# A change to a kernel

A Trainium2 kernel in Tile. Each change is traced through the code before it is run; then its result is given, and at the end why.

## The inputs

From the reference program:

~~~python
kernel_name = 'mk_adaln_d1_jaxref_r4_04c994'
~~~

The reference program's inputs, by name, type and shape:

~~~text
L0_attn_hidden_states: float32 [4, 512, 512]
L0_attn_Wq: float32 [512, 384]
L0_attn_Wk: float32 [512, 384]
L0_attn_Wv: float32 [512, 768]
L0_attn_Wa: float32 [512, 6]
L0_attn_Wb: float32 [512, 6]
L0_attn_Wg: float32 [512, 768]
L0_attn_Wo: float32 [768, 512]
L0_attn_conv_wq: float32 [384, 4]
L0_attn_conv_wk: float32 [384, 4]
L0_attn_conv_wv: float32 [768, 4]
L0_attn_A_log: float32 [6]
L0_attn_dt_bias: float32 [6]
L0_attn_norm_weight: float32 [128]
L0_ffn_w_gate: float32 [2048, 512]
L0_ffn_w_up: float32 [2048, 512]
L0_ffn_w_down: float32 [512, 2048]
L0_c: float32 [4, 512]
L0_wmod: float32 [512, 3072]
~~~

## The kernel

This version passes the check below.

~~~python
from contextlib import ExitStack
import concourse.bass as bass
import concourse.tile as tile
from concourse import mybir
from concourse.masks import make_identity
from concourse._compat import with_exitstack
F32 = mybir.dt.float32
AF = mybir.ActivationFunctionType
ALU = mybir.AluOpType
AX = mybir.AxisListType
PSUM = bass.MemoryType.PSUM
DRAM = bass.MemoryType.DRAM
P = 128
B, T, D = 4, 512, 512
H, DK, DV = 6, 64, 128
FF = 2048
NT = T // P
C = 64
NC = T // C
S = 32
KD = D // P
NP = H // 2
NF = FF // P
NQ = 4
TAPS = 4
EPS = 1e-5
G_FLOOR = -1000.0
FAR = -30000.0
NEVER = -3.0e38
LATER = 4000
@with_exitstack
def adaln_block(
    ctx: ExitStack,
    tc: tile.TileContext,
    x: bass.AP,
    w_q: bass.AP,
    w_k: bass.AP,
    w_v: bass.AP,
    w_ab: bass.AP,
    w_g: bass.AP,
    w_o: bass.AP,
    conv_q: bass.AP,
    conv_k: bass.AP,
    conv_v: bass.AP,
    a_log: bass.AP,
    dt_bias: bass.AP,
    norm_weight: bass.AP,
    w_gate_t: bass.AP,
    w_up_t: bass.AP,
    w_down_t: bass.AP,
    c_t: bass.AP,
    w_mod: bass.AP,
    out: bass.AP,
):
    nc = tc.nc
    vec, act, pool, pe, sp = nc.vector, nc.scalar, nc.gpsimd, nc.tensor, nc.sync
    const = ctx.enter_context(tc.tile_pool(name="const", bufs=1))
    stat = ctx.enter_context(tc.tile_pool(name="stat", bufs=1))
    w1 = ctx.enter_context(tc.tile_pool(name="w1", bufs=1))
    stage_b = ExitStack()
    w2 = stage_b.enter_context(tc.tile_pool(name="w2", bufs=2, side="right"))
    dr = ctx.enter_context(tc.tile_pool(name="dr", bufs=1, space=DRAM))
    ps = ctx.enter_context(tc.tile_pool(name="ps", bufs=2, space=PSUM))
    stage_a = ExitStack()
    pa_ = stage_a.enter_context(tc.tile_pool(name="pa", bufs=2))
    def bank(tag, n, name):
        return ps.tile([P, 512], F32, tag=tag, bufs=n, name=name)
    def fill(name):
        return bank("fill", 3, name)
    scratch = ps.tile([P, 2, 2, 256], F32, tag="prep", bufs=1, name="scratch")
    turn = [0]
    def prep(n):
        turn[0] ^= 1
        return scratch[:, :, turn[0], :n]
    def seq(name):
        return bank("seq", 3, name)
    kd, qd, vd, sd, gd, xmid = ([] for _ in range(6))
    for b in range(B):
        kd.append(dr.tile([P, NP, T], F32, name=f"kd{b}"))
        qd.append(dr.tile([P, NP, T], F32, name=f"qd{b}"))
        vd.append(dr.tile([NT, P, H, DV], F32, name=f"vd{b}"))
        sd.append(dr.tile([NT, DV, H, P], F32, name=f"sd{b}"))
        gd.append(dr.tile([2, 2, H, NT, C + 1], F32, name=f"gd{b}"))
        xmid.append(dr.tile([T, D], F32, name=f"xmid{b}"))
    wsum = [dr.tile([NF // 2, P, 7, 2, P], F32, name=f"wsum{i}") for i in range(2)]
    gate_d = dr.tile([2, B, D], F32, name="gate_d")
    sc_t = const.tile([P, KD, S], F32, name="sc_t")
    pool.memset(sc_t, 0.0)
    c_in = const.tile([P, KD, B], F32, name="c_in")
    sp.dma_start(c_in, c_t.rearrange("(k p) b -> p k b", p=P))
    ident = const.tile([P, P], F32, name="ident")
    make_identity(nc, ident)
    fold = const.tile([P, S], F32, name="fold")
    pool.tensor_add(fold, ident[:, :S], ident[:, S : 2 * S])
    for k in range(2, P // S):
        pool.tensor_add(fold, fold, ident[:, k * S : (k + 1) * S])
    eps = const.tile([P, 1], F32, name="eps")
    pool.memset(eps, EPS)
    mod_t = const.tile([P, 4, KD, B], F32, name="mod_t")
    MOD = {0: 0, 1: 1, 3: 2, 4: 3}
    sel = const.tile([P, 2], F32, name="sel")
    pool.memset(sel, 0.0)
    pool.memset(sel[0:DK, 0:1], 1.0)
    pool.memset(sel[DK:P, 1:2], 1.0)
    upto = const.tile([P, P], F32, name="upto")
    pool.memset(upto, 0.0)
    pool.memset(upto[0:C, 0:C], 1.0)
    pool.memset(upto[C:P, C:P], 1.0)
    pool.affine_select(
        out=upto, in_=upto, pattern=[[1, P]], compare_op=ALU.is_ge, fill=0.0, base=0,
        channel_multiplier=-1,
    )
    far = const.tile([H, NT, 1], F32, name="far")
    pool.memset(far, FAR)
    start = const.tile([P, 2, NT, C + 1], F32, name="start")
    pool.memset(start, NEVER)
    for par in range(2):
        v = start[par * C : (par + 1) * C].rearrange("p u c i -> p (u c) i")[:, :, 1:]
        pool.memset(v, 0.0)
        pool.affine_select(
            out=v, in_=v, pattern=[[0, 2 * NT], [1, C]], compare_op=ALU.is_equal, fill=NEVER,
            base=0, channel_multiplier=-1,
        )
    sc, y8, nk, eq = [], [], [], []
    for b in range(B):
        sc.append(const.tile([P, H, NT], F32, name=f"sc{b}"))
        y8.append(const.tile([P, H, NC], F32, name=f"y8_{b}"))
        nk.append(const.tile([P, H, NT], F32, name=f"nk{b}"))
        eq.append(const.tile([P, H, NT], F32, name=f"eq{b}"))
        pool.memset(y8[b], 0.0)
    warm = const.tile([P, 1], F32, name="warm")
    act.activation(warm, eps, AF.Silu)
    act.activation(sc_t[:, :, :B], c_in, AF.Silu)
    last, steps = [], []
    def between(i):
        if i % 2 and steps:
            steps.pop(0)()
    def after(t):
        pool.tensor_copy(t, last[0][:1, :1])
    def modulation_load(j):
        early = j < 2
        wm = pa_.tile([P, KD, D], F32, tag="ht" if early else "wm", bufs=3 if early else 1, name=f"wm{j}")
        if not early:
            after(wm[:1, 0, :1])
        (act if early else sp).dma_start(
            wm, w_mod[:, j * D : (j + 1) * D].rearrange("(k p) f -> p k f", p=P)
        )
        return j, wm
    def modulation(j, wm):
        pm = fill(f"pm{j}")
        for k in range(KD):
            pe.matmul(pm[k * S : (k + 1) * S, :], sc_t[:, k, :], wm[:, k, :], start=True, stop=True)
        part = pa_.tile([P, D], F32, tag="acc", bufs=4, name=f"part{j}")
        vec.tensor_copy(part, pm)
        if j in MOD:
            pt = fill(f"pmt{j}")[:, : KD * B].rearrange("p (t b) -> p t b", b=B)
            for t in range(KD):
                pe.matmul(pt[:, t, :], part[:, t * P : (t + 1) * P], fold[:, :B], start=True, stop=True)
            vec.tensor_scalar_add(mod_t[:, MOD[j]], pt, 1.0 if j in (1, 4) else 0.0)
            return
        pg = fill(f"pmg{j}")[:B, :]
        pe.matmul(pg, fold[:, :B], part, start=True, stop=True)
        val = pa_.tile([P, D], F32, tag="acc", bufs=4, name=f"val{j}")[:B]
        vec.tensor_copy(val, pg)
        mag = pa_.tile([P, D], F32, tag="acc", bufs=4, name=f"mag{j}")[:B]
        vec.scalar_tensor_tensor(mag, val, -1.0, val, ALU.mult, ALU.max)
        vec.tensor_scalar(val, val, 0.0, 2.0, ALU.is_ge, ALU.mult)
        vec.tensor_scalar_add(val, val, -1.0)
        vec.scalar_tensor_tensor(mag, mag, 0.25, val, ALU.max, ALU.mult)
        pool.dma_start(gate_d[j // 3], mag)
    def weight(src, col, nm):
        t = pa_.tile([P, KD, P], F32, tag="w", bufs=4, name=f"w{nm}")
        sp.dma_start(t, src[:, col * P : (col + 1) * P].rearrange("(k p) f -> p k f", p=P))
        return t
    def load_x(b):
        ts = []
        if b == 2:
            room = w1.tile([P, NT, D], F32, tag="hf", bufs=2, name=f"xt{b}")
        for c in range(NT):
            if b == 2:
                t = room[:, c, :]
            else:
                t = pa_.tile([P, D], F32, tag="xt", bufs=4, name=f"xt{b}_{c}")
            (act if b else sp).dma_start(t, x[b, c * P : (c + 1) * P, :])
            ts.append(t)
        return ts
    for j in (1, 0):
        modulation(*modulation_load(j))
    first_w = weight(w_k, 0, "k0_0")
    xts = load_x(0)
    wab = const.tile([P, KD, S], F32, name="wab")
    pool.memset(wab, 0.0)
    sp.dma_start(wab[:, :, : 2 * H], w_ab.rearrange("(k p) f -> p k f", p=P))
    cw = {}
    for nm, src, n in (("k", conv_k, NP), ("q", conv_q, NP), ("v", conv_v, H)):
        cw[nm] = const.tile([P, n, TAPS], F32, name=f"conv_{nm}")
        sp.dma_start(cw[nm], src.rearrange("(n p) i -> p n i", p=P))
    neg_a = const.tile([P, H], F32, name="neg_a")
    sp.dma_start(neg_a, a_log.partition_broadcast(P))
    act.activation(neg_a, neg_a, AF.Exp)
    pool.tensor_scalar(neg_a, neg_a, -1.0, None, ALU.mult)
    dtb = const.tile([P, H], F32, name="dtb")
    sp.dma_start(dtb, dt_bias.partition_broadcast(P))
    nw = const.tile([P, 1], F32, name="nw")
    sp.dma_start(nw, norm_weight.rearrange("(p o) -> p o", o=1))
    for t in gd:
        for a in range(2):
            sp.dma_start(t[a, 0, :, :, 0:1], far)
    kc, qc, lm1, t11, t22, xs = ([] for _ in range(6))
    for i in range(2):
        kc.append(stat.tile([P, NP, 3, C], F32, name=f"kc{i}"))
        qc.append(stat.tile([P, NP, 3, C], F32, name=f"qc{i}"))
        for t in (kc[i], qc[i]):
            for lo in (0, C):
                pool.tensor_copy(
                    t[lo : lo + C, :, 1, :],
                    ident[lo : lo + C, None, lo : lo + C].broadcast_to([C, NP, C]),
                )
        lm1.append(stat.tile([P, H, 2, C], F32, name=f"lm1_{i}"))
        t11.append(stat.tile([P, H, S], F32, name=f"t11_{i}"))
        t22.append(stat.tile([P, H, S], F32, name=f"t22_{i}"))
        for t in (lm1[i], t11[i], t22[i]):
            pool.memset(t, 0.0)
        t = stat.tile([P, H, C], F32, name=f"xs{i}")
        pool.memset(t, 0.0)
        for par in range(2):
            rows = slice(par * C + S, par * C + C)
            pool.tensor_copy(t[rows, :, S:], ident[rows, None, rows].broadcast_to([S, H, S]))
        xs.append(t)
    def statistics(pool_, xt, mv):
        st = pool_.tile([P, vec.BN_STATS_DIM], F32, tag="st", bufs=2, name="st")
        vec.bn_stats(st, xt)
        vec.bn_aggr(mv, st)
    def normed_t(b, xts):
        ht = pa_.tile([P, KD, T], F32, tag="ht", bufs=3, name=f"ht{b}")
        mv = pa_.tile([P, NT, vec.BN_AGGR_DIM], F32, tag="mv", name=f"mv{b}")
        rstd = pa_.tile([P, NT], F32, tag="rstd", name=f"rstd{b}")
        for c in range(NT):
            statistics(pa_, xts[c], mv[:, c, :])
        act.activation(rstd, mv[:, :, 1], AF.Sqrt, bias=eps)
        vec.reciprocal(rstd, rstd)
        for c in range(NT):
            vec.tensor_scalar(
                xts[c], xts[c], mv[:, c, 0:1], rstd[:, c : c + 1], ALU.subtract, ALU.mult
            )
        for k in range(KD):
            pt = fill(f"pxt{b}_{k}")
            for c in range(NT):
                pe.transpose(pt[:, c * P : (c + 1) * P], xts[c][:, k * P : (k + 1) * P], ident)
            act.activation(
                ht[:, k, :], pt, AF.Identity,
                bias=mod_t[:, 0, k, b : b + 1], scale=mod_t[:, 1, k, b : b + 1],
            )
        return ht
    def decays(bs, hts):
        m = len(bs)
        n = f"{bs[0]}"
        pab = (seq if bs == [0] else fill)(f"pab{n}")
        if m == 1:
            rows = P
            for k in range(KD):
                pe.matmul(
                    pab[k * S : (k + 1) * S, :], wab[:, k, :], hts[bs[0]][:, k, :],
                    start=True, stop=True,
                )
        else:
            rows = m * S
            for k in range(KD):
                for i, b in enumerate(bs):
                    pe.matmul(
                        pab[i * S : (i + 1) * S, :], wab[:, k, :], hts[b][:, k, :],
                        start=(k == 0), stop=(k == KD - 1),
                    )
        ab = pa_.tile([P, T], F32, tag="acc", bufs=4, name=f"ab{n}")[:rows]
        act.copy(ab, pab[:rows])
        pat = (seq if bs == [0] else fill)(f"pat{n}")
        for c in range(NT):
            pe.matmul(
                pat[:, c * P : c * P + m * S], ab[:, c * P : (c + 1) * P],
                fold if m == 1 else ident[:rows, :rows], start=True, stop=True,
            )
        pv = pat.rearrange("p (c b h) -> p b c h", b=P // S, h=S)[:, :m]
        def small(nm):
            return pa_.tile([P, 3, H, NT], F32, tag=nm, bufs=1, name=f"{nm}{n}")[:, :m]
        z, e, t, t2, beta = (small(i) for i in ("z", "e", "t", "t2", "beta"))
        s = e
        gy = pa_.tile([P, 3, 2, H, NT], F32, tag="gy", bufs=1, name=f"gy{n}")[:, :m]
        for i in range(m):
            vec.tensor_tensor(
                z[:, i], pv[:, i, :, 0:H].rearrange("p c h -> p h c"),
                dtb[:, :, None].broadcast_to([P, H, NT]), ALU.add,
            )
        act.activation(beta, pv[:, :, :, H : 2 * H].rearrange("p b c h -> p b h c"), AF.Exp, scale=-1.0)
        flat = [v.rearrange("p b h c -> p (b h c)") for v in (z, e, t, t2, s, beta)]
        fz, fe, ft, ft2, fs, fb = flat
        vec.tensor_scalar_add(fb, fb, 1.0)
        vec.reciprocal(fb, fb)
        vec.scalar_tensor_tensor(fe, fz, -1.0, fz, ALU.mult, ALU.max)
        act.activation(fe, fe, AF.Exp, scale=-1.0)
        vec.tensor_scalar_add(ft, fe, 2.0)
        vec.reciprocal(ft, ft)
        vec.tensor_mul(ft, ft, fe)
        vec.tensor_mul(ft2, ft, ft)
        vec.tensor_scalar_mul(fs, ft2, 1.0 / 17.0)
        for q in (15.0, 13.0, 11.0, 9.0, 7.0, 5.0, 3.0):
            vec.scalar_tensor_tensor(fs, fs, 1.0 / q, ft2, ALU.add, ALU.mult)
        vec.scalar_tensor_tensor(fs, fs, 1.0, ft, ALU.add, ALU.mult)
        vec.tensor_scalar_max(fz, fz, 0.0)
        vec.scalar_tensor_tensor(fs, fs, 2.0, fz, ALU.mult, ALU.add)
        g, y = gy[:, :, 0], gy[:, :, 1]
        for i in range(m):
            vec.tensor_tensor(
                g[:, i], s[:, i], neg_a[:, :, None].broadcast_to([P, H, NT]), ALU.mult
            )
            vec.tensor_scalar_max(g[:, i], g[:, i], G_FLOOR)
        return beta, lambda: stored(bs, m, n, gy, g, y)
    def stored(bs, m, n, gy, g, y):
        pd = (seq if bs == [0] else fill)(f"pd{n}")
        hc = H * NT
        for i in range(m):
            pe.matmul(
                pd[:, i * hc : (i + 1) * hc], upto, g[:, i].rearrange("p h c -> p (h c)"),
                start=True, stop=True,
            )
        act.activation(
            y.rearrange("p b h c -> p b (h c)"), pd[:, : m * hc].rearrange("p (b c) -> p b c", b=m),
            AF.Exp,
        )
        for i, b in enumerate(bs):
            for par in range(2):
                r = slice(par * C, (par + 1) * C)
                pool.tensor_copy(y8[b][r, :, par::2], y[r, i])
            pgt = (seq if bs == [0] else fill)(f"pgt{b}")
            pe.transpose(pgt[: 2 * hc, :P], gy[:, i].rearrange("p a h c -> p (a h c)"), ident)
            gyt = pa_.tile([P, T], F32, tag="acc", bufs=4, name=f"gyt{b}")[: 2 * hc, :P]
            act.copy(gyt, pgt[: 2 * hc, :P])
            act.dma_start(
                gd[b].rearrange("a g h c i -> (g h c) a i")[:, :, 1:],
                gyt.rearrange("p (a i) -> p a i", a=2),
            )
    tails, pending = [], []
    def lagging(tail=None, lag=2):
        if tail is not None:
            tails.append(tail)
        while len(tails) > (lag if tail is not None else 0):
            tails.pop(0)()
    def projected(w, ht, nm):
        pp = fill(f"pp_{nm}")
        for k in range(KD):
            pe.matmul(pp, w[:, k, :], ht[:, k, :], start=(k == 0), stop=(k == KD - 1))
        return pp
    def conv_silu(w, taps, col, ht, nm):
        pp = projected(w, ht, nm)
        acc = pa_.tile([P, T], F32, tag="acc", bufs=4, name=f"acc_{nm}")
        last[:] = [acc]
        act.activation(acc, pp, AF.Copy, scale=taps[:, col, TAPS - 1 : TAPS])
        for i in range(1, TAPS):
            vec.scalar_tensor_tensor(
                acc[:, i:], pp[:, : T - i], taps[:, col, TAPS - 1 - i : TAPS - i], acc[:, i:],
                ALU.mult, ALU.add,
            )
        act.activation(acc, acc, AF.Silu)
        return acc
    def squares(t, dst, p, scale, nm):
        sq = pa_.tile([P, T], F32, tag="sq", bufs=1, name=f"sq_{nm}")
        act.activation(sq, t, AF.Square)
        pn = fill(f"pn_{nm}")
        pv = pn[:, : NT * 2].rearrange("p (c u) -> p c u", u=2)
        for c in range(NT):
            for par in range(2):
                ts = slice(c * P + par * C, c * P + (par + 1) * C)
                pe.matmul(pv[par * C : (par + 1) * C, c, :], sq[:, ts], sel, start=True, stop=True)
        vec.tensor_scalar(
            dst[:, 2 * p : 2 * p + 2, :], pv.rearrange("p c u -> p u c"), scale, None, ALU.mult
        )
    def keys(bs, hts):
        if bs == [0]:
            betas, store = decays(bs, hts)
        sk = {}
        for i, b in enumerate(bs):
            sk[b] = pa_.tile([P, H, NT], F32, tag=f"sk{i}", bufs=1, name=f"sk{b}")
        for p in range(NP):
            w = first_w if bs == [0] and p == 0 else weight(w_k, p, f"k{bs[0]}_{p}")
            for b in bs:
                n = f"k{b}_{p}"
                kt = conv_silu(w, cw["k"], p, hts[b], n)
                act.dma_start(kd[b][:, p, :], kt)
                lagging(lambda a=(kt, sk[b], p, 1.0, n): squares(*a))
            if p == 1 and bs != [0]:
                betas, store = decays(bs, hts)
            if p == (1 if bs == [0] else 2):
                store()
        def scalars():
            for i, b in enumerate(bs):
                act.activation(nk[b], sk[b], AF.Sqrt)
                pool.tensor_scalar(nk[b], nk[b], -1.0, None, ALU.mult)
                vec.reciprocal(sc[b], sk[b])
                vec.scalar_tensor_tensor(sc[b], sc[b], -1.0, betas[:, i], ALU.mult, ALU.mult)
        lagging(scalars)
    def queries(bs, hts):
        for p in range(NP):
            w = weight(w_q, p, f"q{bs[0]}_{p}")
            for b in bs:
                n = f"q{b}_{p}"
                qt = conv_silu(w, cw["q"], p, hts[b], n)
                act.dma_start(qd[b][:, p, :], qt)
                lagging(lambda a=(qt, eq[b], p, float(DK) * EPS, n): squares(*a))
    def values(bs, hts):
        for h in range(H):
            w = weight(w_v, h, f"v{bs[0]}_{h}")
            for b in bs:
                vt = conv_silu(w, cw["v"], h, hts[b], f"v{b}_{h}")
                lagging(lambda a=(b, h, vt): by_token(*a))
                between(h)
    def by_token(b, h, vt):
        pvt = fill(f"pvt{b}_{h}")
        for c in range(NT):
            pe.transpose(pvt[:, c * P : (c + 1) * P], vt[:, c * P : (c + 1) * P], ident)
        v = pa_.tile([P, NT, DV], F32, tag="v", bufs=2, name=f"v{b}_{h}")
        vec.tensor_tensor(
            v, pvt.rearrange("p (c v) -> p c v", c=NT),
            nk[b][:, h, :, None].broadcast_to([P, NT, DV]), ALU.mult,
        )
        sp.dma_start(vd[b][:, :, h, :].rearrange("c p v -> p c v"), v)
    def gates(bs, hts):
        for h in range(H):
            w = weight(w_g, h, f"g{bs[0]}_{h}")
            for b in bs:
                pg = projected(w, hts[b], f"g{b}_{h}")
                sg = pa_.tile([P, T], F32, tag="acc", bufs=4, name=f"sg{b}_{h}")
                act.activation(sg, pg, AF.Silu)
                act.dma_start(
                    sd[b][:, :, h, :].rearrange("c v i -> v c i"), sg.rearrange("p (c i) -> p c i", c=NT)
                )
                if tails:
                    tails.pop(0)()
                between(h)
    ex, at, td, ttd, hf = {}, {}, {}, {}, {}
    def triangles(b):
        n = H * NT * 4
        ad = dr.tile([n, S, S], F32, tag="ad", bufs=2, name=f"ad{b}")
        ec = w2.tile([P, H, NT, C + 1], F32, tag="ec", bufs=1, name=f"ec{b}")
        for par in range(2):
            sp.dma_start(
                ec[par * C : (par + 1) * C].rearrange("p h c i -> p (h c i)"),
                gd[b][par, 0].rearrange("h c i -> (h c i)").partition_broadcast(C),
            )
        kp = w1.tile([P, NP, T], F32, tag="kp", bufs=1, name=f"kp{b}")
        sp.dma_start(kp, kd[b])
        for p in range(NP):
            hs = slice(2 * p, 2 * p + 2)
            ef = ec[:, hs].rearrange("p u c i -> p (u c i)")
            vec.tensor_tensor_scan(
                ef, ef, start.rearrange("p u c i -> p (u c i)"), FAR, ALU.add, ALU.max
            )
            act.activation(ef, ef, AF.Exp)
        for p in range(NP):
            hs = slice(2 * p, 2 * p + 2)
            pool.tensor_tensor(
                ec[:, hs, :, 1:], ec[:, hs, :, 1:],
                sc[b][:, hs, :, None].broadcast_to([P, 2, NT, C]), ALU.mult,
            )
        e = w2.tile([P, 2, H, NT, C], F32, tag="ex", bufs=1, name=f"ex{b}")
        ex[b] = e
        for par in range(2):
            tok = slice(par * C, (par + 1) * C)
            sp.dma_start(
                e[(1 - par) * C : (2 - par) * C, par].rearrange("p h c i -> p (h c) i"),
                gd[b][par, 1].rearrange("h c i -> (h c) i")[:, 1:].partition_broadcast(C),
            )
            sp.dma_start(
                e[tok, par].rearrange("p h c i -> p (h c) i"),
                ec[tok, :, :, 1:].rearrange("p h c i -> p (h c) i"),
            )
        a = w2.tile([P, H, NT, C], F32, tag="at", bufs=1, name=f"at{b}")
        at[b] = a
        for p in range(NP):
            hs = slice(2 * p, 2 * p + 2)
            pv = prep(NT * C).rearrange("p u (c i) -> p u c i", i=C)
            for c in range(NT):
                for par in range(2):
                    ts = slice(c * P + par * C, c * P + (par + 1) * C)
                    for u in range(2):
                        us = slice(u * C, (u + 1) * C)
                        pe.matmul(
                            pv[par * C : (par + 1) * C, u, c, :], kp[us, p, ts], kp[us, p, ts],
                            start=True, stop=True,
                        )
            vec.tensor_tensor(a[:, hs], pv, ec[:, hs, :, 1:], ALU.mult)
        for r in range(4):
            rows = slice(r * S, (r + 1) * S)
            sp.dma_start(
                ad.rearrange("(g r) j i -> r j g i", r=4)[r],
                a[rows, :, :, (r % 2) * S : (r % 2 + 1) * S].rearrange("p h c i -> p (h c) i"),
            )
        pm = w1.tile([n, S, S], F32, tag="pm", name=f"pm_{b}")
        sp.dma_start(pm, ad)
        t = w1.tile([n, S, S], F32, tag="ti", name=f"ti_{b}")
        tmp = w1.tile([n, S * S // 4], F32, tag="tip", name=f"tip_{b}")
        vec.tensor_copy(t, pm.rearrange("p j i -> p i j"))
        vec.memset(t.rearrange("p i j -> p (i j)")[:, :: S + 1], 1.0)
        with tc.high_priority(-LATER if b else 0):
            for j in range(1, S - 1):
                m = S - 1 - j
                v = tmp[:, : m * j].rearrange("p (i c) -> p i c", c=j)
                vec.tensor_tensor(
                    v, pm[:, j, j + 1 :, None].broadcast_to([n, m, j]),
                    t[:, j : j + 1, :j].broadcast_to([n, m, j]), ALU.mult,
                )
                vec.tensor_add(t[:, j + 1 :, :j], t[:, j + 1 :, :j], v)
        vec.tensor_copy(pm, t.rearrange("p i c -> p c i"))
        td[b] = dr.tile([n, S, S], F32, tag="td", bufs=2, name=f"td{b}")
        ttd[b] = dr.tile([n, S, S], F32, tag="ttd", bufs=2, name=f"ttd{b}")
        sp.dma_start(td[b], t)
        sp.dma_start(ttd[b], pm)
    def operands(b, c):
        n = f"{b}_{c}"
        i = (b * NT + c) % 2
        r = w2.tile([P, 2, H, DV], F32, tag="r", bufs=2, name=f"r{n}")
        for par in range(2):
            rows = slice(par * C, (par + 1) * C)
            sp.dma_start(r[rows, par], vd[b][c, rows])
        if c == 0:
            pool.memset(r[C:P, 0], 0.0)
        for par in range(2):
            ts = slice(c * P + par * C, c * P + (par + 1) * C)
            sp.dma_start(kc[i][:, :, 2 * par, :], kd[b][:, :, ts])
            sp.dma_start(qc[i][:, :, 2 * par, :], qd[b][:, :, ts])
        l = w2.tile([P, H, 4, C], F32, tag="l", bufs=2, name=f"l{n}")
        yk = w2.tile([P, H, 2, C], F32, tag="yk", bufs=1, name=f"yk{n}")
        for p in range(NP):
            pv = prep(4 * C).rearrange("p u (s i) -> p u s i", i=C)
            for par in range(2):
                for u in range(2):
                    us = slice(u * C, (u + 1) * C)
                    pe.matmul(
                        pv[:, u, 2 * par : 2 * par + 2, :], kc[i][us, p, par : par + 2, :],
                        qc[i][us, p, par : par + 2, :], start=True, stop=True,
                    )
            hs = slice(2 * p, 2 * p + 2)
            e = ex[b][:, :, hs, c, :].rearrange("p a h i -> p h a i")
            vec.tensor_tensor(l[:, hs, 1:3, :], pv[:, :, 0:4:3, :], e, ALU.mult)
            vec.tensor_tensor(
                l[:, hs, 0:4:3, :], pv[:, :, 1:3, :],
                e[:, :, :, C - 1 : C].broadcast_to([P, 2, 2, C]), ALU.mult,
            )
            vec.tensor_tensor(
                yk[:, hs], pv[:, :, 1:3, :],
                y8[b][:, hs, 2 * c : 2 * c + 2, None].broadcast_to([P, 2, 2, C]), ALU.mult,
            )
        it = lm1[i]
        tb, ttb = (t[b].rearrange("(h c r) i j -> c r i h j", c=NT, r=4)[c] for t in (td, ttd))
        for par in range(2):
            r0 = par * C
            sp.dma_start(t11[i][r0 : r0 + S], tb[2 * par])
            sp.dma_start(t22[i][r0 + S : r0 + C], ttb[2 * par + 1])
            sp.dma_start(it[r0 : r0 + S, :, par, :S], ttb[2 * par])
        halves = [slice(0, C), slice(C, P)]
        px = prep(H * S).rearrange("p a (h i) -> p a h i", i=S)
        for h in range(H):
            for par, hv in enumerate(halves):
                pe.matmul(
                    px[hv, par, h], at[b][hv, h, c], t11[i][hv, h], start=True, stop=True
                )
        for par, hv in enumerate(halves):
            act.copy(xs[i][hv, :, :S], px[hv, par])
        pxt = prep(H * S).rearrange("p a (h i) -> p a h i", i=S)
        for h in range(H):
            for par, hv in enumerate(halves):
                pe.matmul(pxt[hv, par, h], xs[i][hv, h], t22[i][hv, h], start=True, stop=True)
        for par, hv in enumerate(halves):
            act.copy(it[hv, :, par, S:], pxt[hv, par])
        for hs in (slice(0, 3), slice(3, 6)):
            pw = prep(3 * C).rearrange("p a (h i) -> p a h i", i=C)
            for h in range(3):
                for par, hv in enumerate(halves):
                    pe.matmul(
                        pw[halves[1 - par], par, h], yk[hv, hs.start + h, par],
                        it[hv, hs.start + h, par], start=True, stop=True,
                    )
            vec.tensor_copy(it[C:P, hs, 0, :], pw[C:P, 0])
            act.copy(it[0:C, hs, 1, :], pw[0:C, 1])
        return dict(r=r, l=l, it=it)
    def scan(b, c, st, after):
        n = f"{b}_{c}"
        r, l, it = st["r"], st["l"], st["it"]
        o = w2.tile([P, H, DV], F32, tag="o", bufs=2, name=f"o{n}")
        for par in range(2):
            tok = slice(par * C, (par + 1) * C)
            cha = slice((1 - par) * C, (2 - par) * C)
            groups = [slice(0, 3), slice(3, 6)]
            pf = seq(f"pf{n}_{par}")[:, : 3 * DV].rearrange("p (h v) -> p h v", h=3)
            for h in range(3):
                for g in range(2):
                    pe.matmul(
                        pf[g * C : (g + 1) * C, h], it[:, 3 * g + h, par], r[:, par, 3 * g + h],
                        start=True, stop=True,
                    )
            for g, hs in enumerate(groups):
                act.copy(r[tok, par, hs], pf[g * C : (g + 1) * C])
            for hs in groups:
                pm = seq(f"pm{n}_{par}_{hs.start}")[:, : 3 * DV].rearrange("p (h v) -> p h v", h=3)
                for h in range(3):
                    pe.matmul(
                        pm[:, h], l[:, hs.start + h, 2 * par : 2 * par + 2, :],
                        r[:, par, hs.start + h], start=True, stop=True,
                    )
                nxt = r[tok, 1, hs] if par == 0 else after["r"][tok, 0, hs] if after else None
                if nxt is not None:
                    vec.tensor_copy(nxt, pm[tok])
                act.copy(o[tok, hs], pm[cha])
            if pending:
                pending.pop(0)()
        return o
    def finish(b, c, o, ga):
        n = f"{b}_{c}"
        sg = w2.tile([P, H, P], F32, tag="sg", bufs=2, name=f"sg{n}")
        sp.dma_start(sg, sd[b][c])
        xr = w2.tile([P, D], F32, tag="xr", bufs=1, name=f"xr{n}")
        sp.dma_start(xr, x[b, c * P : (c + 1) * P, :])
        osq = w2.tile([P, H, DV], F32, tag="ot", bufs=1, name=f"osq{n}")
        pool.tensor_mul(osq, o, o)
        ms = w2.tile([P, H], F32, tag="ms", name=f"ms{n}")
        vec.tensor_reduce(ms, osq, AX.X, ALU.add)
        vec.scalar_tensor_tensor(ms, ms, 1.0 / DV, eq[b][:, :, c], ALU.mult, ALU.add)
        act.activation(ms, ms, AF.Sqrt)
        vec.reciprocal(ms, ms)
        pool.tensor_tensor(o, o, ms[:, :, None].broadcast_to([P, H, DV]), ALU.mult)
        pending.append(lambda: project(b, c, o, ga, sg, xr))
    def project(b, c, o, ga, sg, xr):
        n = f"{b}_{c}"
        ot = w2.tile([P, H, P], F32, tag="ot", bufs=1, name=f"ot{n}")
        for hs in (slice(0, 3), slice(3, 6)):
            pot = seq(f"pot{n}_{hs.start}")[:, : 3 * P].rearrange("p (h i) -> p h i", h=3)
            for h in range(3):
                pe.transpose(pot[:, h], o[:, hs.start + h, :], ident)
            vec.scalar_tensor_tensor(ot[:, hs], pot, nw, sg[:, hs], ALU.mult, ALU.mult)
        pw = seq(f"pwo{n}")
        for h in range(H):
            pe.matmul(pw, ot[:, h, :], wo[:, h, :], start=(h == 0), stop=(h == H - 1))
        tmp = w1.tile([P, D], F32, tag="tmpa", name=f"tmpa{n}")
        vec.tensor_mul(tmp, pw, ga)
        pool.tensor_add(xr, xr, tmp)
        sp.dma_start(xmid[b][c * P : (c + 1) * P, :], xr)
        mv = w2.tile([P, vec.BN_AGGR_DIM], F32, tag="mv", name=f"mvf{n}")
        rstd = w2.tile([P, 1], F32, tag="rstd", name=f"rstdf{n}")
        statistics(w2, xr, mv)
        act.activation(rstd, mv[:, 1:2], AF.Sqrt, bias=eps)
        vec.reciprocal(rstd, rstd)
        xn = w1.tile([P, D], F32, tag="tmpa", name=f"xn{n}")
        vec.tensor_scalar(xn, xr, mv[:, 0:1], rstd, ALU.subtract, ALU.mult)
        pending.append(lambda: turned(b, c, xn))
    def turned(b, c, xn):
        pt = seq(f"pxn{b}_{c}")
        for k in range(KD):
            pe.transpose(pt[:, k * P : (k + 1) * P], xn[:, k * P : (k + 1) * P], ident)
        for k in range(KD):
            act.activation(
                hf[b][:, k, c * P : (c + 1) * P], pt[:, k * P : (k + 1) * P], AF.Identity,
                bias=mod_t[:, 2, k, b : b + 1], scale=mod_t[:, 3, k, b : b + 1],
            )
    def delta_rule(b):
        ga = w1.tile([P, D], F32, tag="ga", name=f"ga{b}")
        sp.dma_start(ga, gate_d[0, b].partition_broadcast(P))
        hf[b] = w1.tile([P, KD, T], F32, tag="hf", bufs=2, name=f"hf{b}")
        st = operands(b, 0)
        for c in range(NT):
            nxt = operands(b, c + 1) if c + 1 < NT else None
            o = scan(b, c, st, nxt)
            finish(b, c, o, ga)
            st = nxt
    def complete():
        while pending:
            pending.pop(0)()
    TH = T // 2
    def weight_sums():
        for i in range(NF // 2):
            for src, dst, nm in ((w_gate_t, wsum[0], "g"), (w_up_t, wsum[1], "u")):
                w = pa_.tile([P, 7, 2, P], F32, tag="wm", bufs=1, name=f"ws{nm}{i}")
                for a, rows in enumerate((w[:, 0:2], w[:, 4:7:2])):
                    cols = slice((2 * i + a) * P, (2 * i + a + 1) * P)
                    for h in range(2):
                        sp.dma_start(
                            rows[:, h],
                            src[h * TH : (h + 1) * TH, cols].rearrange("(k p) f -> p k f", p=P),
                        )
                a11, a12, s2, s1, a21, s4, a22 = (w[:, j] for j in range(7))
                pool.tensor_add(s1, a21, a22)
                pool.tensor_sub(s2, s1, a11)
                pool.tensor_sub(a21, a11, a21)
                pool.tensor_sub(s4, a12, s2)
                pool.dma_start(dst[i], w)
    def feed_forward(b):
        nonlocal pd_
        gb = pc_.tile([P, D], F32, tag="gb", bufs=1, name=f"gb{b}")
        sp.dma_start(gb, gate_d[1, b].partition_broadcast(P))
        xm = []
        for c in range(NT):
            t = pc_.tile([P, D], F32, tag="xm", bufs=NT, name=f"xm{b}_{c}")
            sp.dma_start(t, xmid[b][c * P : (c + 1) * P, :])
            xm.append(t)
        ht = hf[b]
        b11, b12, b21, b22 = (
            ht[:, 2 * i : 2 * i + 2, j * TH : (j + 1) * TH] for i in range(2) for j in range(2)
        )
        more = ahead.pop("hs", None)
        if more is None:
            more = pc_.tile([P, 3, 2, TH], F32, tag="hs", bufs=1, name=f"hs{b}")
        t1, t2, t3, t4 = more[:, 0], more[:, 1], b12, more[:, 2]
        vec.tensor_sub(t1, b12, b11)
        vec.tensor_sub(t2, b22, t1)
        vec.tensor_sub(t3, b22, b12)
        vec.tensor_sub(t4, b21, t2)
        hids, wdn = {}, {}
        tdn, acc, left = {}, {}, {}
        fast = {2: [1, 2, 3], 3: [0, 1, 2]}.get(b, [])
        def down(q):
            for c in range(NT):
                pd = fill(f"pd{b}_{q}_{c}")
                for i in range(NQ):
                    pe.matmul(
                        pd, hids[q, i // 2][:, i % 2, c * P : (c + 1) * P],
                        wdn[q, i // 2][:, i % 2, :], start=(i == 0), stop=(i == NQ - 1),
                    )
                tmp = pc_.tile([P, D], F32, tag="tmpf", bufs=1, name=f"tmpf{b}_{q}_{c}")
                vec.tensor_mul(tmp, pd, gb)
                pool.tensor_add(xm[c], xm[c], tmp)
                if q == NF // NQ - 1:
                    sp.dma_start(out[b, c * P : (c + 1) * P, :], xm[c])
        def left_factors(q, j):
            hid = hids[q, j]
            a11, a12, a21, a22 = (
                hid[:, k, i * TH : (i + 1) * TH] for i in range(2) for k in range(2)
            )
            t = pd_.tile([P, 3, TH], F32, tag="sd", bufs=4, name=f"sd{b}_{q}_{j}")
            s1, s2, s4 = (t[:, k] for k in range(3))
            pool.tensor_add(s1, a21, a22)
            pool.tensor_sub(s2, s1, a11)
            pool.tensor_sub(a21, a11, a21)
            pool.tensor_sub(s4, a12, s2)
            left[q, j] = a11, a12, a22, a21, s1, s2, s4
        def down_by_seven(q):
            sums = {}
            for j in range(2):
                a11, a12, a22, a21, s1, s2, s4 = left[q, j]
                wd = wdn[q, j].rearrange("p j (h d) -> p j h d", h=2)
                d1, d2, d4, d3 = (tdn[q, j][:, k] for k in range(4))
                sums[j] = [
                    (a11, wd[:, 0, 0]), (a12, wd[:, 1, 0]), (s2, d2), (s1, d1), (a21, d3),
                    (s4, wd[:, 1, 1]), (a22, d4),
                ]
            for c in range(2):
                if q == fast[0]:
                    acc[c] = pd_.tile([P, 7, 2 * P], F32, tag=f"acc{c}", bufs=1, name=f"acc{b}_{c}")
                for k in range(7):
                    o = half(f"pds{b}_{q}_{c}_{k}")
                    for j in range(2):
                        l, r = sums[j][k]
                        pe.matmul(o, l[:, c * P : (c + 1) * P], r, start=j == 0, stop=j == 1)
                    if q == fast[0]:
                        act.copy(acc[c][:, k], o)
                    else:
                        vec.tensor_add(acc[c][:, k], o, acc[c][:, k])
        def quarter(q):
            if q not in fast:
                return down(q)
            down_by_seven(q)
            if q == fast[-1]:
                seven_to_output()
        def seven_to_output():
            for c in range(2):
                p1, p2, p6, p5, p7, p3, p4 = (acc[c][:, k] for k in range(7))
                vec.tensor_add(p6, p6, p1)
                vec.tensor_add(p7, p7, p6)
                vec.tensor_add(p1, p1, p2)
                vec.tensor_add(p2, p6, p5)
                vec.tensor_add(p2, p2, p3)
                vec.tensor_add(p4, p4, p7)
                vec.tensor_add(p5, p5, p7)
                for i, lo, hi in ((c, p1, p2), (c + 2, p4, p5)):
                    for k, v in enumerate((lo, hi)):
                        ds = slice(k * TH, (k + 1) * TH)
                        vec.tensor_mul(v, v, gb[:, ds])
                        pool.tensor_add(xm[i][:, ds], xm[i][:, ds], v)
                    if fast[-1] == NQ - 1:
                        sp.dma_start(out[b, i * P : (i + 1) * P, :], xm[i])
        halves = []
        def half(n):
            if not halves:
                t = fill(f"ph{n}")
                halves.extend((t[:, :TH], t[:, TH:]))
            return halves.pop(0)
        def two_blocks(o, n, src, i):
            w = pc_.tile([P, 7, 2, P], F32, tag="fw", bufs=2, name=f"w{n}")
            sp.dma_start(w[:, :4], src[i // 2][:, :4])
            sp.dma_start(w[:, 4:], src[i // 2][:, 4:])
            a11, a12, s2, s1, s3, s4, a22 = (w[:, j] for j in range(7))
            def product(l, r):
                o = half(n)
                for k in range(2):
                    pe.matmul(o, l[:, k], r[:, k], start=k == 0, stop=k == 1)
                return o
            c11, c12, c21, c22 = (o[:, i, j] for i in range(2) for j in range(2))
            p1, u, v, p5 = c11, c12, c21, c22
            act.copy(p1, product(a11, b11))
            pp2 = product(a12, b21)
            vec.tensor_add(u, product(s2, t2), p1)
            vec.tensor_add(c11, pp2, p1)
            act.copy(p5, product(s1, t1))
            vec.tensor_add(v, product(s3, t3), u)
            vec.tensor_add(u, u, p5)
            vec.tensor_add(c22, v, p5)
            vec.tensor_add(c12, product(s4, b22), u)
            vec.tensor_add(c21, product(a22, t4), v)
        for i in range(0, NF, 2):
            q, j = divmod(i, NQ)
            j //= 2
            cs = slice(i * P, (i + 2) * P)
            wd = pc_.tile([P, 2, D], F32, tag="fwd", bufs=2, name=f"wdn{b}_{i}")
            sp.dma_start(wd, w_down_t[cs, :].rearrange("(j p) d -> p j d", p=P))
            wdn[q, j] = wd
            hid = pc_.tile([P, 2, T], F32, tag="hid", bufs=3, name=f"hid{b}_{i}")
            up = ahead.pop("up", None)
            if up is None:
                up = pc_.tile([P, 2, T], F32, tag="up", bufs=2, name=f"up{b}_{i}")
            for o, nm, src in ((hid, "g", wsum[0]), (up, "u", wsum[1])):
                two_blocks(o.rearrange("p a (h t) -> p a h t", h=2), f"{nm}{b}_{i}", src, i)
            act.activation(hid, hid, AF.Silu)
            vec.tensor_mul(hid, hid, up)
            hids[q, j] = hid
            if i == 2:
                complete()
                if b == 2:
                    stage_b.close()
                    pd_ = ctx.enter_context(
                        tc.tile_pool(name="pd", bufs=2, side="right", reuse_waits="tile")
                    )
            if q in fast:
                for k in (j,):
                    t = pd_.tile([P, 4, 2 * P], F32, tag="td", bufs=4, name=f"td{b}_{q}_{k}")
                    wd = wdn[q, k].rearrange("p j (h d) -> p j h d", h=2)
                    d1, d2, d4, d3 = (t[:, m] for m in range(4))
                    pool.tensor_sub(d1, wd[:, 0, 1], wd[:, 0, 0])
                    pool.tensor_sub(d2, wd[:, 1, 1], d1)
                    pool.tensor_sub(d4, wd[:, 1, 0], d2)
                    pool.tensor_sub(d3, wd[:, 1, 1], wd[:, 0, 1])
                    tdn[q, k] = t
                    left_factors(q, k)
            if j == 0 and q > 0:
                quarter(q - 1)
        quarter(NF // NQ - 1)
    pd_ = None
    hts = {0: normed_t(0, xts)}
    keys([0], hts)
    queries([0], hts)
    rest = list(range(1, B))
    xts = {b: load_x(b) for b in rest[:2]}
    loaded = []
    def step(j):
        if loaded:
            modulation(*loaded.pop())
        if j < 6:
            loaded.append(modulation_load(j))
    steps.extend(lambda j=j: step(j) for j in range(2, 7))
    values([0], hts)
    triangles(0)
    for b in rest[:2]:
        hts[b] = normed_t(b, xts[b])
    gates([0], hts)
    for b in rest[2:]:
        hts[b] = normed_t(b, load_x(b))
    wo = const.tile([P, H, D], F32, name="wo")
    after(wo[:1, 0, :1])
    sp.dma_start(wo, w_o.rearrange("(h p) f -> p h f", p=P))
    delta_rule(0)
    keys(rest, hts)
    queries(rest, hts)
    complete()
    weight_sums()
    values([1], hts)
    gates([1], hts)
    triangles(1)
    values(rest[1:], hts)
    delta_rule(1)
    gates([2], hts)
    complete()
    gates([3], hts)
    stage_a.close()
    pc_ = ctx.enter_context(tc.tile_pool(name="pc", bufs=2, reuse_waits="tile"))
    ahead = dict(
        hs=pc_.tile([P, 3, 2, TH], F32, tag="hs", bufs=1, name="hs0"),
        up=pc_.tile([P, 2, T], F32, tag="up", bufs=2, name="up0_0"),
    )
    triangles(2)
    feed_forward(0)
    delta_rule(2)
    triangles(3)
    feed_forward(1)
    delta_rule(3)
    feed_forward(2)
    feed_forward(3)
_PRE = "L0_attn_"
def kernel(**inputs):
    import numpy as np
    import concourse.bacc as bacc
    from concourse.bass_utils import run_bass_kernel_spmd
    a = {k: np.asarray(v) for k, v in inputs.items()}
    laid_out = [
        ("x", a[_PRE + "hidden_states"]),
        ("w_q", a[_PRE + "Wq"]),
        ("w_k", a[_PRE + "Wk"]),
        ("w_v", a[_PRE + "Wv"]),
        ("w_ab", np.concatenate([a[_PRE + "Wa"], a[_PRE + "Wb"]], axis=1)),
        ("w_g", a[_PRE + "Wg"]),
        ("w_o", a[_PRE + "Wo"]),
        ("conv_q", a[_PRE + "conv_wq"]),
        ("conv_k", a[_PRE + "conv_wk"]),
        ("conv_v", a[_PRE + "conv_wv"]),
        ("a_log", a[_PRE + "A_log"]),
        ("dt_bias", a[_PRE + "dt_bias"]),
        ("norm_weight", a[_PRE + "norm_weight"]),
        ("w_gate_t", a["L0_ffn_w_gate"].T),
        ("w_up_t", a["L0_ffn_w_up"].T),
        ("w_down_t", a["L0_ffn_w_down"].T),
        ("c_t", a["L0_c"].T),
        ("w_mod", a["L0_wmod"]),
    ]
    nc = bacc.Bacc("TRN2", target_bir_lowering=False, num_devices=1)
    arrays, args = {}, []
    for name, v in laid_out:
        v = np.ascontiguousarray(v)
        arrays[f"in_{name}_dram"] = v
        args.append(
            nc.dram_tensor(f"in_{name}_dram", v.shape, mybir.dt.from_np(v.dtype), kind="ExternalInput").ap()
        )
    out = nc.dram_tensor("out_dram", (B, T, D), F32, kind="ExternalOutput").ap()
    with tile.TileContext(nc) as tc:
        adaln_block(tc, *args, out)
    r = run_bass_kernel_spmd(nc, [arrays], core_ids=[0])
    return r.results[0]["out_dram"]
~~~

## The check

Each version is built for the chip and then run in the instruction-level simulator with its race detector on. The run must end, and the outputs must be finite and agree with the reference within bounds. A version can fail by a data race, a semaphore race, a deadlock, NaN or inf, wrong values, a read of memory that it has not written, or a refusal by the build. The simulator fills memory that was never written with NaN and refuses most reads of bytes that still belong to an earlier tile. Tile gives a tile its slot at its first write; tiles of one tag take their slots in the order in which the code first writes them, while other ready work may be reordered; a deadlock over slots is found when the kernel is built.

## Change 1, to the kernel above

~~~diff
--- before.py
+++ after.py
@@ -692,11 +692,12 @@
                 pool.dma_start(dst[i], w)
     def feed_forward(b):
         nonlocal pd_
-        gb = pc_.tile([P, D], F32, tag="gb", bufs=1, name=f"gb{b}")
+        own = pd_ if b == B - 1 else pc_
+        gb = own.tile([P, D], F32, tag="gb", bufs=1, name=f"gb{b}")
         sp.dma_start(gb, gate_d[1, b].partition_broadcast(P))
         xm = []
         for c in range(NT):
-            t = pc_.tile([P, D], F32, tag="xm", bufs=NT, name=f"xm{b}_{c}")
+            t = own.tile([P, D], F32, tag="xm", bufs=NT, name=f"xm{b}_{c}")
             sp.dma_start(t, xmid[b][c * P : (c + 1) * P, :])
             xm.append(t)
         ht = hf[b]
@@ -836,19 +837,21 @@
                         tc.tile_pool(name="pd", bufs=2, side="right", reuse_waits="tile")
                     )
             if q in fast:
-                for k in (j,):
-                    t = pd_.tile([P, 4, 2 * P], F32, tag="td", bufs=4, name=f"td{b}_{q}_{k}")
-                    wd = wdn[q, k].rearrange("p j (h d) -> p j h d", h=2)
-                    d1, d2, d4, d3 = (t[:, m] for m in range(4))
-                    pool.tensor_sub(d1, wd[:, 0, 1], wd[:, 0, 0])
-                    pool.tensor_sub(d2, wd[:, 1, 1], d1)
-                    pool.tensor_sub(d4, wd[:, 1, 0], d2)
-                    pool.tensor_sub(d3, wd[:, 1, 1], wd[:, 0, 1])
-                    tdn[q, k] = t
-                    left_factors(q, k)
+                t = pd_.tile([P, 4, 2 * P], F32, tag="td", bufs=4, name=f"td{b}_{q}_{j}")
+                wd = wdn[q, j].rearrange("p j (h d) -> p j h d", h=2)
+                d1, d2, d4, d3 = (t[:, m] for m in range(4))
+                pool.tensor_sub(d1, wd[:, 0, 1], wd[:, 0, 0])
+                pool.tensor_sub(d2, wd[:, 1, 1], d1)
+                pool.tensor_sub(d4, wd[:, 1, 0], d2)
+                pool.tensor_sub(d3, wd[:, 1, 1], wd[:, 0, 1])
+                tdn[q, j] = t
+                left_factors(q, j)
             if j == 0 and q > 0:
                 quarter(q - 1)
-        quarter(NF // NQ - 1)
+        if b == 2:
+            pending.append(lambda: quarter(NQ - 1))
+        else:
+            quarter(NQ - 1)
     pd_ = None
     hts = {0: normed_t(0, xts)}
     keys([0], hts)
~~~

### Trace

1. The diff, hunk by hunk.
 - `own = pd_ if b == B - 1 else pc_`: for b = 3, `gb` ([P, 512] F32, bufs 1) and `xm` (bufs 4) move from pool `pc` to pool `pd`.
 - The `for k in (j,)` wrapper goes and `k` becomes `j`. This touches tags `td` and `sd`, and keys `tdn[q, j]` and `left[q, j]`.
 - The end of `feed_forward`: for b = 2, `quarter(NQ - 1)` is appended to `pending`. For other b it still runs there. This moves readers of `hid`, `fwd`, `td`, `sd`, `acc0/1`, `gb`, `xm` and users of PSUM tag `fill`.

2. Is `pd_` a pool when `own` is read for b = 3? It is set by `nonlocal pd_` inside `feed_forward(2)` at `if i == 2: ... if b == 2`. `feed_forward(3)` comes afterwards, so `own` is a real pool. For b = 0, 1, 2 `own` is `pc_`, opened before `feed_forward(0)`.

3. Does `pd` still fit on the right side, where `w2` stood?
 - `pd` holds `td` 4 × 4096 = 16384, `sd` 4 × 3072 = 12288 and `acc0` + `acc1` 2 × 7168 = 14336, in all 43008 bytes. The added `gb` 2048 and `xm` 8192 make 53248.
 - `w2` held `ec` 6240, `ex` 12288, `at` 6144, `r` 12288, `l` 12288, `yk` 3072, `o` 6144, `sg` 6144, `xr` 2048 and `ot` 3072, which is 69728 plus small tiles.
 - The pool stays about 16 KiB below the room that `w2` had used, so space is no obstacle.

4. The loop rewrite. `for k in (j,)` ran once with k = j, and the new body has the same four `pool.tensor_sub` with the same operands. The variable `k` is not read afterwards in that scope. No behaviour changes.

5. Who writes `gb` and `xm` for b = 3? `sp.dma_start(gb, gate_d[1, b]...)` and `sp.dma_start(t, xmid[b]...)` write them whole before any `vec.tensor_mul(v, v, gb[:, ds])` or `pool.tensor_add(xm...)`. `xmid[3]` is written by `project`, appended in `finish` during `delta_rule(3)`. All of its `project` calls have to be traced before `feed_forward(3)`, and `complete()` at i = 2 of `feed_forward(2)` empties the list. The data exists. The move also keeps b = 2's `gb` and `xm` alive while b = 3's are loaded, so those two tags do not collide.

6. When does the deferred call run? After `feed_forward(2)` the only remaining call is `feed_forward(3)`. There the list is drained by `complete()` inside the `for i` loop under `if i == 2`. That line comes after `two_blocks` for i = 0 and i = 2, after the `Silu`, and after `vec.tensor_mul(hid, hid, up)` of i = 2. The closure is that of b = 2, with its own `hids`, `left`, `wdn`, `acc`, `gb` and `xm`, so the names resolve correctly. 3 is in `fast` = [1, 2, 3], so `down_by_seven(3)` runs and then `seven_to_output()`.

7. Which tiles does it read? `left[3, j]` = `a11, a12, a22, a21, s1, s2, s4`. The first four are views of `hid = hids[q, j]`, that is hid2_12 (j = 0) and hid2_14 (j = 1). `wdn[3, 0]` and `wdn[3, 1]` are wdn2_12 and wdn2_14. `tdn[3, *]` and `sd` take two of four slots each. Both hid tiles and both fwd tiles must therefore stay until these matmuls finish.

8. Tag `fwd`, bufs 2: wdn2_12 and wdn2_14 fill both slots. wdn3_0's DMA must wait for the deferred quarter. Does that alone close a cycle? Its readers in the first two trips are `pool.tensor_sub(d1, ...)` and the like, feeding `td` of b = 3, which the deferred quarter does not read. That wait could be satisfied by reordering, provided the quarter can itself run.

9. Tag `hid`, bufs 3, by hand.
 - At the end of `feed_forward(2)` the slots hold hid2_10, hid2_12 and hid2_14.
 - hid2_10 is (q = 2, j = 1). Its last reader is `quarter(2)`, called at i = 12, so it becomes free.
 - i = 0 of b = 3: hid3_0 takes that slot. Its readers include `quarter(0)` at i = 4, so it is held.
 - i = 2 of b = 3: hid3_2 needs a slot. The three are held by hid3_0, hid2_12 and hid2_14. Its first write, `act.copy(p1, product(a11, b11))`, waits for hid2_12 or hid2_14, whose last readers are in the deferred quarter, traced after it.

10. Can the deferred matmuls be scheduled ahead of that blocked write? They write to `half(...)`, which takes `fill` banks.
 - `halves` of b = 2 is empty at that point: each i uses 14 halves and each `down_by_seven` uses 14, all even. The first deferred product needs a fresh `fill` tile.
 - `fill` has bufs 3 and its tiles are first written in code order. The fills of b = 3, i = 2 come before it.
 - For tag "g" of i = 2, products 1 and 2 share one bank, 3 and 4 the next, 5 and 6 the third, and 7 opens a fourth.
 - The first bank is emptied by the copy to `p1` and by `vec.tensor_add(c11, pp2, p1)`, with `p1` = `c11` inside hid3_2, so it is never released. The next two are emptied into `u`, `c11`, `p5` and `v`, also in hid3_2.
 - All three `fill` slots stay taken, product 7 has no bank, and the deferred quarter's bank stands behind it in order.

11. The cycle: the write of hid3_2 waits for the release of hid2_12 or hid2_14. That release waits for the matmuls of `quarter(3)` of b = 2. Those wait for a `fill` bank that follows the banks of i = 2. Those banks wait for the write of hid3_2. Could `reuse_waits="tile"` on `pc` loosen it? The rest of `pc`'s rule is not printed, but a slot whose tile still has unissued readers cannot be handed on in any event.

12. Remaining places. `acc0/1` have bufs 1, and b = 3 first writes them in `quarter(0)` at i = 4, after the deferred quarter, so they add no cycle. `td` and `sd` have 4 slots against 2 held and 2 new by i = 2, which fits. `complete()` pops before calling, and `quarter` appends nothing, so the drain itself ends.

13. Weighing. Space, pool choice, closures and the loop rewrite hold. The deferral moves the last readers of two of the three `hid` slots past the first write of a tile that needs one of them, and the in-order `fill` banks prevent reordering around it. This holds on every schedule and would be met while Tile assigns slots, before any value is computed. The forecast is a deadlock over slots found by the build.

Verdict before the run: it deadlocks (chance of passing: 3 in 100).

### Result

The version deadlocked.

~~~text
DeadlockException: Deadlock detected!
Tile wdn3_0_7658 (needed by I-7659, InstDMACopy from kernel.py::821) is waiting for a slot of tag 'fwd' of pool 'pc' (bufs=2); all of that tag's slots are held by wdn2_12_7444, wdn2_14_7568.
Tile hid3_2_7735 (needed by I-7743, InstTensorCopy from kernel.py::806) is waiting for a slot of tag 'hid' of pool 'pc' (bufs=3); all of that tag's slots are held by hid2_12_7446, hid2_14_7570, hid3_0_7660.
Tile phg3_2_7763 (needed by I-7764, InstMatmult from kernel.py::802) is waiting for a slot of tag 'fill' of pool 'ps' (bufs=3); all of that tag's slots are held by phg3_2_7740, phg3_2_7746, phg3_2_7754.
Tile wg3_4_7895 (needed by I-7896, InstDMACopy from kernel.py::796) is waiting for a slot of tag 'fw' of pool 'pc' (bufs=2); all of that tag's slots are held by wg3_2_7737, wu3_2_7767.
If the tiles on a line above must be live at the same time, raise bufs= for their tag or give some of them another tag.
  line 940, in kernel: with tile.TileContext(nc) as tc:
~~~

## Trying a fix

Step 11 found this cycle: hid3_2 waits on hid2_12 and hid2_14, whose release needs the deferred quarter's fill bank, queued behind phg3_2_7763. wdn3_0 waits on the same quarter. wg3_4 waits behind the stalled i = 2 products, the readers of wg3_2 and wu3_2.

~~~diff
--- before.py
+++ after.py
@@ -830,5 +830,5 @@
             vec.tensor_mul(hid, hid, up)
             hids[q, j] = hid
-            if i == 2:
+            if i == (0 if b == B - 1 else 2):
                 complete()
                 if b == 2:
~~~

For b = 3 the drain now follows trip i = 0, whose hid3_0 takes the slot of hid2_10 and whose 14 halves fill whole banks. The deferred quarter therefore precedes the first write of hid3_2, as quarter(q - 1) does elsewhere. wdn3_0 still waits, but none of the quarter's operands needs it. The drain for b = 2 stays before stage_b.close(). No space is added; the remaining risk is a fault in the moved gb and xm. Chance of passing: 90 in 100.

The patched version passed the check.

The run confirms that draining `pending` in trip i = 0 of b = 3 ends the slot deadlock, with `gb` and `xm` still in `pd`; the patched version was not run on a chip. The patch cures the fault for the check. It gives up the deferral past trip i = 2: the b = 2 quarter is now traced behind only one trip of b = 3.

## Why change 1 failed

The deciding rule is the check's: tiles of one tag are first written in the order in which the code writes them. Other ready work may be reordered, but the deferred products cannot take `fill` banks ahead of those that the code writes earlier. Before the change, `quarter(NF // NQ - 1)` at the end of each call put the last readers of the final `hid` tiles before any tile of the next call.

On a chip. The build stops while the instructions are being ordered, so no program exists and nothing reaches a chip.

The trace in hindsight. The forecast was right, and steps 9 to 11 decided it.

Step 10 has one slip: "The next two are emptied into `u`, `c11`, `p5` and `v`". `c11` takes the second product, from the first bank. Banks two and three go to `u`, `p5`, `v` and `c12`, the last being `u` itself. All lie in the same `hid` tile, so the cycle stands.

Step 11 left `reuse_waits="tile"` partly open; the result shows that it does not free the slots here. Step 8 rightly saw `fwd` full and judged that this wait could be met if the quarter can itself run. The patched version leaves `fwd` at two slots and passes, which bears that out. The trace did not mention `fw`, where a load also waits.

To carry over. When a call that is the last reader of rotating tiles is deferred into a later phase, count for each tag it reads how many new tiles are first written before the deferred point. Where they outnumber the free slots, check that no tag from which the deferred call itself must take a tile, in PSUM or in SBUF, is filled, in code order, by work waiting on those same slots.
